# A change to a kernel

A Trainium2 kernel in raw Bass. Each change is traced through the code before it is run; then its result is given, and at the end why.

## The inputs

From the reference program:

~~~python
kernel_name = 'mk_sandwich_d1_jaxref_r8_7b5ef3'
~~~

The reference program's inputs, by name, type and shape:

~~~text
L0_attn_x: float32 [4, 512, 128]
L0_attn_Wq: float32 [128, 128]
L0_attn_bq: float32 [128]
L0_attn_Wk: float32 [128, 128]
L0_attn_bk: float32 [128]
L0_attn_Wv: float32 [128, 128]
L0_attn_bv: float32 [128]
L0_attn_Wo: float32 [128, 128]
L0_attn_bo: float32 [128]
L0_attn_rel_bias: float32 [32, 16]
L0_attn_W1: float32 [128, 128]
L0_attn_b1: float32 [128]
L0_attn_W2: float32 [128, 128]
L0_attn_b2: float32 [128]
L0_ffn_ln_scale: float32 [128]
L0_ffn_ln_bias: float32 [128]
L0_ffn_gate_w: float32 [8, 128]
L0_ffn_Wg: float32 [8, 128, 256]
L0_ffn_Wu: float32 [8, 128, 256]
L0_ffn_Wd: float32 [8, 256, 128]
L0_ffn_sWg: float32 [128, 256]
L0_ffn_sWu: float32 [128, 256]
L0_ffn_sWd: float32 [256, 128]
~~~

## The kernel

This version passes the check below. Parts that the changes do not touch are left out, as marked.

~~~python
from contextlib import ExitStack
import numpy as np
import concourse.bass as bass
from concourse import mybir
ALU = mybir.AluOpType
ACT = mybir.ActivationFunctionType
AX = mybir.AxisListType
F32 = mybir.dt.float32
F32R = mybir.dt.float32r
BF16 = mybir.dt.bfloat16
U32 = mybir.dt.uint32
P = 128
D = 128
NT = 16
NG = 4
HT = 4
G16 = 16
DH = 8
TL = 32
NPOS = G16 * TL
KT = 4
NE = 8
INTER = 256
NX = NE + 1
EPS = 1e-5
STACK = 48
MAXROW = 96
MW = NPOS + 12
NEAR = 1023
LAG_B = 4
LAG_C = 12
def build(nc, x, ident, wq, wk, wv, bq, bk, bvt, wo, bo, w1, b1, w2, b2, relb, onehot,
          lns, lnb, gate, iota8, wexp, out):
    n_step = NT + 4
    biasF = nc.dram_tensor("biasF", [16, 1024], F32, kind="Internal").ap()
    stackQ = nc.dram_tensor("stackQ", [6, DH, G16, NT * P], BF16, kind="Internal").ap()
    stackK = nc.dram_tensor("stackK", [6, DH, G16, NT * P], BF16, kind="Internal").ap()
    attD = nc.dram_tensor("attD", [NT, P, NPOS], F32, kind="Internal").ap()
    relD = nc.dram_tensor("relD", [NG, P, NPOS], F32, kind="Internal").ap()
    with ExitStack() as ctx:
        def sb(name, shape, dt=F32):
            return ctx.enter_context(nc.sbuf_tensor(name, shape, dt))
        def sem(name):
            return ctx.enter_context(nc.semaphore(name))
        bank = [ctx.enter_context(nc.psum_tensor(f"bank{n}", [P, 512], F32)) for n in range(8)]
        score_ps, scoreT_ps = bank[0:2], bank[2:4]
        pv_ps, m0_ps, m1_ps, m2_ps = bank[4:8]
        ident_s = sb("ident_s", [P, P])
# ... lines 49 to 60 left out
        wh = sb("wh", [P, NX, 768], F32R)
        wl = sb("wl", [P, NX, 768], F32R)
        x_s = sb("x_s", [P, NT, D])
        x0b = sb("x0b", [P, NT, D])
# ... lines 65 to 71 left out
        st6 = sb("st6", [P, 4, 6])
        mv4 = sb("mv4", [P, 4, 2])
        ve4 = sb("ve4", [P, 4])
        rs4 = sb("rs4", [P, 4])
        x0g = sb("x0g", [P, 4, D])
        arena = sb("arena", [P, 10752])
# ... lines 78 to 88 left out
        with nc.sbuf_tensor("wraw", [P, NX, 768], F32) as wraw:
            pass
        with ExitStack() as early:
            stQ = [early.enter_context(nc.sbuf_tensor(f"stQ{n}", [P, HT, NPOS], BF16)) for n in range(4)]
            stK = [early.enter_context(nc.sbuf_tensor(f"stK{n}", [P, HT, NPOS], BF16)) for n in range(4)]
        hh = sb("hh", [P, 3, 2, 512], F32R)
        hl = sb("hl", [P, 3, 2, 512], F32R)
# ... lines 96 to 98 left out
        E = arena[:, 0:4096].rearrange("p (r x) -> p r x", r=8)
# ... lines 100 to 115 left out
        mva, mvf, mv1 = sb("mva", [P, 2]), sb("mvf", [P, 2]), sb("mv1", [P, 2])
        rsa, rsf, rst = sb("rsa", [P, 1]), sb("rsf", [P, 1]), sb("rst", [P, 1])
        vfe, v1e = sb("vfe", [P, 1]), sb("v1e", [P, 1])
        nba, nbf, nb1 = sb("nba", [P, 1]), sb("nbf", [P, 1]), sb("nb1", [P, 1])
        sg = arena[:, 0:1024].rearrange("p (a x) -> p a x", a=2)
        hf = arena[:, 1024:2048].rearrange("p (a x) -> p a x", a=2)
        lnu = arena[:, 2048:2560].rearrange("p (t d) -> p t d", t=4)
        o_sb = arena[:, 2560:3072].rearrange("p (t d) -> p t d", t=4)
        m8 = arena[:, 4096:4224].rearrange("p (t e) -> p t e", t=NT)
        ix8 = arena[:, 4224:4352].bitcast(U32).rearrange("p (t e) -> p t e", t=NT)
        ixf = arena[:, 4352:4480].rearrange("p (t e) -> p t e", t=NT)
        lsh = arena[:, 4480:4608].rearrange("p (t e) -> p t e", t=NT)
        msh = arena[:, 4608:4736].rearrange("p (t e) -> p t e", t=NT)
        el = arena[:, 4736:4864].rearrange("p (t e) -> p t e", t=NT)
        em = arena[:, 4864:4992].rearrange("p (t e) -> p t e", t=NT)
        eq = arena[:, 4992:5120].rearrange("p (t e) -> p t e", t=NT)
        W = arena[:, 5120:5248].rearrange("p (t e) -> p t e", t=NT)
        zs, ta, tb = (arena[:, 5248 + 16 * n:5264 + 16 * n] for n in range(3))
        wn = arena[:, 5312:5344].rearrange("p (r t) -> p r t", r=2)
        acc = x0b
        s_pcst = sem("pcst")
        s_perm = sem("perm")
        s_id_in = sem("id_in")
        s_x_in = sem("x_in")
        s_w_in = sem("w_in")
        s_w_att_in = sem("w_att_in")
# ... lines 142 to 225 left out
        s_xlo_done = sem("xlo_done")
        s_lg_mm = sem("lg_mm")
        s_lg_ev = sem("lg_ev")
        s_r_chain = sem("r_chain")
        s_r_exp = sem("r_exp")
        s_r_pow = sem("r_pow")
        s_gu_mm = sem("gu_mm")
        s_sg_done = sem("sg_done")
        s_hf_done = sem("hf_done")
        s_hh_done = sem("hh_done")
        s_hl_done = sem("hl_done")
        s_y_mm = sem("y_mm")
        s_cmb = sem("cmb")
        s_acc_chain = sem("acc_chain")
        s_fin_st = sem("fin_st")
        s_fin_pw = sem("fin_pw")
        s_fin_u = sem("fin_u")
        s_fin_o = sem("fin_o")
        s_out_w = sem("out_w")
        stk_in = [sem(f"stk_in{n}") for n in range(2)]
        def pos(count):
            return not isinstance(count, int) or count > 0
        pads = iter(range(96))
        def settle(ve):
            place = next(pads)
            ve.memset(pad[:, place:place + 1], 0.0)
        def steps(e, body):
            for u in range(4):
                body(0, u, True)
            with e.Fori(1, NG) as i:
                for u in range(4):
                    body(i, u, False)
            for u in range(4):
                body(NG, u, True)
        def groups(e, body):
            body(0)
            with e.Fori(1, NG) as g:
                body(g)
        class Lag:
            def __init__(self, i, u, static, lag):
                q, r = divmod(u - lag, 4)
                self.r, self.par, self.q = r, r % 2, i + q
                self.t = 4 * self.q + r
                self.on = not static or 0 <= self.t < NT
        block = ctx.enter_context(nc.Block())
        @block.sync
        def _(sp):
            sp.dma_start(x_s[:], x.rearrange("(t p) d -> p t d", p=P)).then_inc(s_x_in, 16)
            sp.dma_start(ident_s[:], ident).then_inc(s_id_in, 16)
            for dst, src in ((wq_s, wq), (wk_s, wk), (wv_s, wv), (bq_s, bq), (bk_s, bk), (bv_s, bvt), (bo_s, bo)):
                sp.dma_start(dst[:], src).then_inc(s_w_in, 16)
            sp.dma_start(relb_s[:], relb).then_inc(s_w_att_in, 16)
            sp.dma_start(onehot_s, onehot).then_inc(s_w_att_in, 16)
            for dst, src in ((wo_s, wo), (w1_s, w1), (b1_s, b1), (w2_s, w2), (b2_s, b2), (lns_s, lns), (lnb_s, lnb),
                             (gate_s, gate), (iota_s, iota8)):
                sp.dma_start(dst[:], src).then_inc(s_w_att_in, 16)
            sp.dma_start(wraw[:], wexp).then_inc(s_w_moe_in, 16)
            def write_parts(g):
                for a, dst in ((0, stackQ), (1, stackK)):
                    sp.wait_ge(s_lo0, 2 * g + a + 1)
                    view = dst.rearrange("c d g x -> (d g) c x")[:, :, bass.ds(g * 512, 512)]
                    if a == 0:
                        sp.dma_start(view[:, 0:3, :], parts[:, 0, 0:1, :].to_broadcast([P, 3, 512])).then_inc(s_stk_w, 16)
                        sp.dma_start(view[:, 3:5, :], parts[:, 0, 1:2, :].to_broadcast([P, 2, 512])).then_inc(s_stk_w, 16)
                        sp.dma_start(view[:, 5:6, :], parts[:, 0, 2:3, :]).then_inc(s_stk_w, 16)
                    else:
                        sp.dma_start(view[:, 0:3, :], parts[:, 1, 0:3, :]).then_inc(s_stk_w, 16)
                        sp.dma_start(view[:, 3:5, :], parts[:, 1, 0:2, :]).then_inc(s_stk_w, 16)
                        sp.dma_start(view[:, 5:6, :], parts[:, 1, 0:1, :]).then_inc(s_stk_w, 16)
# ... lines 295 to 298 left out
            def relative_windows(g):
                if pos(g):
                    sp.wait_ge(s_rel_mm, g)
                for g4 in range(4):
                    window = bass.AP(tensor=biasF.tensor, offset=biasF.offset + g4 + g * 4096,
                                     ap=[[G16, TL], [1024, HT], [1, MW]])
                    sp.dma_start(toep[32 * g4:32 * g4 + 32], window).then_inc(s_toep_in, 16)
                sp.wait_ge(s_rel_ev, g + 1)
                sp.dma_start(relD[bass.ds(g, 1)].rearrange("o p x -> (o p) x"), rel_sb).then_inc(s_rel_w, 16)
            groups(sp, relative_windows)
            sp.wait_ge(s_stk_w, 16 * 24)
            sp.wait_ge(s_rel_w, 16 * NG)
            sp.wait_ge(s_rel_mm, NG)
            def load(T):
                t = T.t
                if pos(2 * (t - 1)):
                    sp.wait_ge(s_perm, 2 * (t - 1))
                for dst, src in ((rawQ, stackQ), (rawK, stackK)):
                    sp.dma_start(dst[:, T.par], src.rearrange("c d g x -> (c d) g x")[:, :, bass.ds(t * P, P)]).then_inc(stk_in[T.par], 16)
            def body(i, u, static):
                T = Lag(i, u, static, 0)
                if T.on:
                    load(T)
                T = Lag(i, u, static, 2)
# ... lines 323 to 326 left out
                T = Lag(i, u, static, 3)
                if T.on:
# ... lines 329 to 331 left out
                    for c in (0, DH):
                        src = bass.AP(tensor=attD.tensor, offset=base + c * NPOS, ap=ap)
                        sp.dma_start(nd[:, T.par, c // DH, :], src).then_inc(s_at_in, 16)
                    src = bass.AP(tensor=relD.tensor, offset=relD.offset + T.r * (P * NPOS) + T.q * (DH * NPOS), ap=ap)
                    sp.dma_start(nd[:, T.par, 2, :], src).then_inc(s_at_in, 16)
            steps(sp, body)
            out_v = out.rearrange("(t p) d -> p t d", p=P)
            def store_results(g):
                sp.wait_ge(s_fin_o, g + 1)
                sp.dma_start(out_v[:, bass.ds(g * 4, 4), :], o_sb).then_inc(s_out_w, 16)
            groups(sp, store_results)
            sp.wait_ge(s_out_w, 16 * NG)
        @block.gpsimd
        def _(po):
            po.memset(mhalf[:], -0.5).then_inc(s_pcst, 1)
            po.memset(vap[:, :, :, DH:], 1.0).then_inc(s_pcst, 1)
            po.wait_ge(s_w_in, 16 * 7)
            po.wait_ge(s_pcst, 2)
            def normalised_input(g):
                po.wait_ge(s_ve0, g + 1)
                po.tensor_tensor(rs4[:], ve4[:], mhalf[:, 0:4], ALU.pow).then_inc(s_pw0, 1)
                po.wait_ge(s_ap0, 4 * g + 4)
                with_bias = x0b[:, bass.ds(g * 4, 4), :]
                po.tensor_tensor(with_bias, x0g[:], bo_s[:].rearrange("p (o d) -> p o d", o=1).to_broadcast([P, 4, D]),
                                 ALU.add).then_inc(s_x0b_done, 1)
            groups(po, normalised_input)
            for e in range(NX):
                po.wait_ge(s_wh_done, e + 1)
                po.tensor_tensor(wl[:, e, :], wraw[:, e, :], wh[:, e, :].bitcast(F32), ALU.subtract).then_inc(s_wl_done, 1)
                if e % 2 == 1 and e < 8:
                    g = e // 2
                    po.wait_ge(s_va0, NG)
                    if pos(g):
                        po.wait_ge(s_rel_mm, g)
                    src = va[:].rearrange("p (b r) h d -> p r h b d", r=4)[:, g]
                    po.tensor_copy(vt4, src).then_inc(s_vt_done, 1)
            po.wait_ge(s_wl_done, NX)
            po.wait_ge(s_vt_done, NG)
            for n in range(4):
                po.memset(stK[n][:], 0.0).then_inc(s_zeros_done, 1)
# ... lines 372 to 375 left out
            def body(i, u, static):
                T = Lag(i, u, static, 1)
                if T.on:
                    if pos(4 * (T.t - 1)):
                        po.wait_ge(s_pv_mm, 4 * (T.t - 1))
                    po.tensor_copy(vap[:, T.par, :, 0:DH], va[:, bass.ds(T.t, 1)].rearrange("p o h d -> p (o h) d")).then_inc(s_vap_done, 1)
                F = Lag(i, u, static, 4)
                A = Lag(i, u, static, 3)
                if F.on:
# ... lines 385 to 387 left out
                    po.tensor_tensor(x1_s[:, bass.ds(F.t, 1), :].rearrange("p o d -> p (o d)"), uu[:],
                                     x_s[:, bass.ds(F.t, 1), :].rearrange("p o d -> p (o d)"), ALU.add).then_inc(s_x1_done, 1)
                if F.on:
                    po.wait_ge(s_v1_done, F.t + 1)
# ... lines 392 to 395 left out
                if F.on:
                    po.wait_ge(s_xfT_ev, F.t + 1)
                    po.tensor_tensor(xlo[:, bass.ds(F.t * P, P)], xfT[:, F.par], xhi[:, bass.ds(F.t * P, P)].bitcast(F32),
                                     ALU.subtract).then_inc(s_xlo_done, 1)
                if A.on:
                    po.wait_ge(s_ab_done, A.t + 1)
                    po.tensor_tensor(abb2[:, A.par], ab[:], b2_s[:], ALU.add).then_inc(s_abb_done, 1)
            po.wait_ge(s_w_att_in, 16 * 11)
            steps(po, body)
            po.wait_ge(s_r_chain, 3)
            po.tensor_tensor(tb, ta, mhalf[:], ALU.pow).then_inc(s_r_pow, 1)
            def group(g):
                for n in range(NX):
                    for h in range(2):
                        po.wait_ge(s_hh_done, 18 * g + 2 * n + h + 1)
                        po.tensor_tensor(hl[:, n % 3, h], hf[:, h], hh[:, n % 3, h].bitcast(F32), ALU.subtract).then_inc(s_hl_done, 1)
                po.wait_ge(s_fin_st, 2 * g + 2)
                po.tensor_tensor(rs4[:], ve4[:], mhalf[:, 0:4], ALU.pow).then_inc(s_fin_pw, 1)
                po.wait_ge(s_fin_u, 4 * g + 4)
                if pos(16 * g):
                    po.wait_ge(s_out_w, 16 * g)
                po.tensor_tensor(o_sb, lnu, x1_s[:, bass.ds(g * 4, 4), :], ALU.add).then_inc(s_fin_o, 1)
            group(0)
            with po.Fori(1, NG) as g:
                group(g)
        @block.vector
        def _(ve):
            ve.memset(pv_ps[:], 0.0).then_inc(s_cst, 1)
            ve.wait_ge(s_x_in, 16)
            ve.wait_ge(s_w_in, 16 * 7)
            def split_inputs(g):
                settle(ve)
                for k in range(4):
                    ve.bn_stats(st6[:, k, :], x_s[:, bass.ds(g * 4 + k, 1), :].rearrange("p o d -> p (o d)")).then_inc(s_st0, 1)
                ve.wait_ge(s_st0, 4 * g + 4)
                settle(ve)
                for k in range(4):
                    ve.bn_aggr(mv4[:, k, :], st6[:, k, :]).then_inc(s_mv0, 1)
                ve.wait_ge(s_mv0, 4 * g + 4)
                ve.tensor_scalar(ve4[:], mv4[:, :, 1], EPS, None, ALU.add).then_inc(s_ve0, 1)
                ve.wait_ge(s_pw0, g + 1)
                if pos(g):
# ... lines 438 to 440 left out
                for k in range(4):
                    ve.tensor_scalar(x0g[:, k], x_s[:, bass.ds(g * 4 + k, 1), :].rearrange("p o d -> p (o d)"),
                                     mv4[:, k, 0:1], rs4[:, k:k + 1], ALU.subtract, ALU.mult).then_inc(s_ap0, 1)
                for a in range(2):
                    ve.wait_ge(s_qf0, 4 * g + 2 * a + 2)
                    ve.tensor_tensor(rem[:, a], qf[:, a], parts[:, a, 0], ALU.subtract).then_inc(s_r0, 1)
                    ve.wait_ge(s_r0, 2 * g + a + 1)
                    ve.tensor_copy(parts[:, a, 1], rem[:, a]).then_inc(s_mid0, 1)
                    ve.wait_ge(s_mid0, 2 * g + a + 1)
                    ve.tensor_tensor(parts[:, a, 2], rem[:, a], parts[:, a, 1], ALU.subtract).then_inc(s_lo0, 1)
                ve.wait_ge(s_v_mm, g + 1)
                for kt in range(KT):
                    ve.tensor_tensor(
                        va[:, bass.ds(g * 4, 4), kt::KT, :].rearrange("p t h d -> p (t h) d"),
                        m2_ps[:].rearrange("p (h k d) -> p h k d", h=16, k=KT)[:, :, kt, :],
                        bv_s[:, 8 * kt:8 * kt + 8].rearrange("p (o d) -> p o d", o=1).to_broadcast([P, 16, 8]),
                        ALU.add).then_inc(s_va0, 1)
            groups(ve, split_inputs)
            ve.wait_ge(s_w_att_in, 16 * 11)
            ve.tensor_scalar(gates_s[:], gate_s[:], lns_s[:], None, ALU.mult).then_inc(s_gs_done, 1)
            ve.wait_ge(s_gs_done, 1)
            ve.tensor_copy(gates_h[:], gates_s[:]).then_inc(s_gh_done, 1)
# ... lines 463 to 469 left out
            def body(i, u, static):
                L = Lag(i, u, static, 0)
                C = Lag(i, u, static, 1)
                A = Lag(i, u, static, 3)
                F = Lag(i, u, static, 4)
                for k in range(16):
# ... lines 476 to 483 left out
                    B = Lag(i, u, static, 0 if k >= LAG_B else 1)
# ... lines 485 to 549 left out
            links = [0]
            def link(ins):
                links[0] += 1
                ins.then_inc(s_r_chain, 1)
                ve.wait_ge(s_r_chain, links[0])
            def bc(v):
                return v.rearrange("p (t o) -> p t o", o=1).to_broadcast([P, NT, NE])
# ... lines 557 to 562 left out
            ve.wait_ge(s_lg_mm, 1)
            ve.tensor_tensor(lsh, m1_ps[:, 0:P].rearrange("p (t e) -> p t e", t=NT), bc(tb), ALU.mult).then_inc(s_lg_ev, 1)
            ve.wait_ge(s_lg_ev, 1)
            link(ve.tensor_tensor(logit[:], lsh, cb_s[:].rearrange("p (o e) -> p o e", o=1).to_broadcast([P, NT, NE]), ALU.add))
            for t in range(NT):
# ... lines 568 to 579 left out
            for r in range(2):
                link(ve.tensor_tensor(wn[:, r], em[:, :, r], ta, ALU.mult))
            for r in range(2):
                link(ve.tensor_tensor(eq, iota_s[:].rearrange("p (o e) -> p o e", o=1).to_broadcast([P, NT, NE]),
                                      ixf[:, :, r:r + 1].to_broadcast([P, NT, NE]), ALU.is_equal))
                link(ve.tensor_tensor(W if r == 0 else lsh, eq, bc(wn[:, r]), ALU.mult))
            link(ve.tensor_tensor(W, W, lsh, ALU.add))
            def group(g):
                def combine(n):
                    ve.wait_ge(s_y_mm, 9 * g + n + 1)
                    ys = bank[4 + n % 3][:].rearrange("p (t d) -> p t d", t=4)
                    if n == 0:
                        ve.tensor_copy(acc[:, bass.ds(g * 4, 4), :], ys).then_inc(s_cmb, 4)
                    else:
                        ve.wait_ge(s_cmb, 36 * g + 4 * n)
                        for k in range(4):
                            a = acc[:, bass.ds(g * 4 + k, 1), :].rearrange("p o d -> p (o d)")
                            w = W[:, bass.ds(g * 4 + k, 1), n - 1:n].rearrange("p o e -> p (o e)")
                            ve.scalar_tensor_tensor(out=a, in0=ys[:, k, :], scalar=w, in1=a,
                                                    op0=ALU.mult, op1=ALU.add).then_inc(s_cmb, 1)
                for n in range(NX):
                    for h in range(2):
                        f = 18 * g + 2 * n + h
                        ve.wait_ge(s_sg_done, f + 1)
                        if pos(f - 1):
                            ve.wait_ge(s_hl_done, f - 1)
                        ve.tensor_tensor(hf[:, h], sg[:, h], bank[2 * h + 1][:], ALU.mult).then_inc(s_hf_done, 1)
                    if n > 0:
                        combine(n - 1)
                combine(NX - 1)
                ve.wait_ge(s_cmb, 36 * g + 36)
                settle(ve)
                for k in range(4):
                    ve.bn_stats(st6[:, k, :], acc[:, bass.ds(g * 4 + k, 1), :].rearrange("p o d -> p (o d)")).then_inc(s_acc_chain, 1)
                ve.wait_ge(s_acc_chain, 8 * g + 4)
                settle(ve)
                for k in range(4):
                    ve.bn_aggr(mv4[:, k, :], st6[:, k, :]).then_inc(s_acc_chain, 1)
                ve.wait_ge(s_acc_chain, 8 * g + 8)
                ve.tensor_scalar(ve4[:], mv4[:, :, 1], EPS, None, ALU.add).then_inc(s_fin_st, 2)
                ve.wait_ge(s_fin_pw, g + 1)
                if pos(g):
                    ve.wait_ge(s_fin_o, g)
                for k in range(4):
                    ve.tensor_scalar(lnu[:, k], acc[:, bass.ds(g * 4 + k, 1), :].rearrange("p o d -> p (o d)"),
                                     mv4[:, k, 0:1], rs4[:, k:k + 1], ALU.subtract, ALU.mult).then_inc(s_fin_u, 1)
            group(0)
            with ve.Fori(1, NG) as g:
                group(g)
        @block.scalar
        def _(ac):
            ac.wait_ge(s_w_in, 16 * 7)
            def project_inputs(g):
                ac.wait_ge(s_trT, g + 1)
                if pos(g):
                    ac.wait_ge(s_v_mm, g)
                ac.activation(x0T, m0_ps[:], ACT.Copy).then_inc(s_evT, 1)
                for a, (psq, bias) in enumerate(((bank[0], bq_s), (bank[1], bk_s))):
                    ac.wait_ge(s_q_mm, 2 * g + a + 1)
# ... lines 639 to 645 left out
            for h in range(2):
                ac.wait_ge(s_f_mm, h + 1)
                ac.activation(f_sb[:, 512 * h:512 * h + 512], bank[h][0:16, :], ACT.Copy).then_inc(s_f_ev, 1)
            def relative_evacuation(g):
                ac.wait_ge(s_rel_mm, g + 1)
                if pos(16 * g):
                    ac.wait_ge(s_rel_w, 16 * g)
                ac.activation(rel_sb.rearrange("p (g l) -> p l g", g=G16),
                              pv_ps[:, ::-1].rearrange("p (l g) -> p l g", l=TL), ACT.Copy).then_inc(s_rel_ev, 1)
            groups(ac, relative_evacuation)
            def body(i, u, static):
                A = Lag(i, u, static, 3)
                F = Lag(i, u, static, 4)
                V = Lag(i, u, static, 2)
                for k in range(16):
                    T = Lag(i, u, static, 1 if k >= LAG_C else 2)
# ... lines 662 to 667 left out
                    if k == 1 and F.on:
                        ac.wait_ge(s_abT_mm, F.t + 1)
                        ac.activation(abT[:], m2_ps[:, 0:P], ACT.Copy).then_inc(s_abT_ev, 1)
                    if k == 3 and F.on:
                        ac.wait_ge(s_ff1_mm, F.t + 1)
                        ac.activation(ff1[:], m2_ps[:, 0:P], ACT.Identity, bias=b1_s[:]).then_inc(s_ff1_ev, 1)
                    if k == 8 and F.on:
                        ac.wait_ge(s_nf_done, F.t + 1)
# ... lines 676 to 683 left out
                    if k == 15 and V.on:
                        ac.wait_ge(s_pv_mm, 4 * V.t + 4)
                        if pos(16 * V.t):
                            ac.wait_ge(s_at_w, 16 * V.t)
                        ac.activation(pv_sb[:].rearrange("p g l -> p (g l)"), pv_ps[:], ACT.Copy).then_inc(s_pv_ev, 1)
                        ac.wait_ge(s_pv_ev, V.t + 1)
                        ac.dma_start(attD[bass.ds(V.t, 1)].rearrange("o p x -> (o p) x"),
                                     pv_sb[:].rearrange("p g l -> p (g l)")).then_inc(s_at_w, 16)
                    if k == 15 and F.on:
                        ac.wait_ge(s_xfT_mm, F.t + 1)
                        ac.activation(xhi[:, bass.ds(F.t * P, P)], m0_ps[:, 0:P], ACT.Copy).then_inc(s_xhi_ev, 1)
                        ac.activation(xfT[:, F.par], m0_ps[:, 0:P], ACT.Copy).then_inc(s_xfT_ev, 1)
            ac.wait_ge(s_w_att_in, 16 * 11)
            steps(ac, body)
            ac.wait_ge(s_r_chain, 8)
            ac.activation(el, lsh, ACT.Exp).then_inc(s_r_exp, 1)
            ac.activation(em, msh, ACT.Exp).then_inc(s_r_exp, 1)
            def group(g):
                for n in range(NX):
                    for h in range(2):
                        f = 18 * g + 2 * n + h
                        ac.wait_ge(s_gu_mm, f + 1)
                        if pos(f - 1):
                            ac.wait_ge(s_hf_done, f - 1)
                        ac.activation(sg[:, h], bank[2 * h][:], ACT.Silu).then_inc(s_sg_done, 1)
                    for h in range(2):
                        f = 18 * g + 2 * n + h
                        ac.wait_ge(s_hf_done, f + 1)
                        if pos(9 * g + n - 2):
                            ac.wait_ge(s_y_mm, 9 * g + n - 2)
                        ac.activation(hh[:, n % 3, h], hf[:, h], ACT.Copy).then_inc(s_hh_done, 1)
            group(0)
            with ac.Fori(1, NG) as g:
                group(g)
        @block.tensor
        def _(pe):
            pe.wait_ge(s_id_in, 16)
            pe.wait_ge(s_w_in, 16 * 7)
            def transpose_and_project(g):
                pe.wait_ge(s_ap0, 4 * g + 4)
                if pos(g):
                    pe.wait_ge(s_evT, g)
                for k in range(4):
                    tr = pe.transpose(m0_ps[:, k * P:(k + 1) * P], x0g[:, k], ident_s[:])
                tr.then_inc(s_trT, 1)
                pe.wait_ge(s_evT, g + 1)
                if pos(4 * g):
                    pe.wait_ge(s_qf0, 4 * g)
                pe.matmul(bank[0][:], wq_s[:], x0T, start=True, stop=True).then_inc(s_q_mm, 1)
                pe.matmul(bank[1][:], wk_s[:], x0T, start=True, stop=True).then_inc(s_q_mm, 1)
                if pos(4 * g):
                    pe.wait_ge(s_va0, 4 * g)
                for h in range(16):
                    for g4 in range(4):
                        mm = pe.matmul(m2_ps[32 * g4:32 * g4 + 32, TL * h:TL * h + 32], x0T[:, TL * h:TL * h + 32],
                                       wv_s[:, 32 * g4:32 * g4 + 32], start=True, stop=True)
                mm.then_inc(s_v_mm, 1)
            groups(pe, transpose_and_project)
            pe.wait_ge(s_w_att_in, 16 * 11)
            pe.wait_ge(s_qf0, 16)
            for h in range(2):
                pe.matmul(bank[h][0:16, :], relb_s[:], onehot_s[:, 512 * h:512 * h + 512], start=True, stop=True).then_inc(s_f_mm, 1)
            pe.wait_ge(s_va0, 16)
            pe.matmul(m1_ps[:, 0:NE], lnb_s[:].to_broadcast([P, P]), gate_s[:], start=True, stop=True).then_inc(s_cb_mm, 1)
            pe.wait_ge(s_cst, 1)
            def relative_products(g):
                pe.wait_ge(s_vt_done, g + 1)
                pe.wait_ge(s_toep_in, 64 * g + 64)
                if pos(g):
                    pe.wait_ge(s_rel_ev, g)
                for kt in range(KT):
                    for j in range(HT):
                        mm = pe.matmul(pv_ps[32 * j:32 * j + 32, :], vt4[:, KT * j + kt].rearrange("p b d -> p (b d)"),
                                       toep[:, j, 4 * kt:4 * kt + NPOS], start=(kt == 0), stop=(kt == KT - 1))
                mm.then_inc(s_rel_mm, 1)
            groups(pe, relative_products)
            pe.wait_ge(s_rel_ev, NG)
            pe.wait_ge(s_f_ev, 2)
            pe.wait_ge(s_cb_done, 1)
            def body(i, u, static):
                M = Lag(i, u, static, 1)
                A = Lag(i, u, static, 3)
                F = Lag(i, u, static, 4)
                for k in range(16):
# ... lines 768 to 794 left out
                    B = Lag(i, u, static, 0 if k >= LAG_B else 1)
                    if B.on:
# ... lines 797 to 802 left out
                        pe.matmul(score_ps[k % 2][:], stQ[B.r][0:MAXROW, j, P * qt:P * qt + P],
                                  stK[B.r][0:MAXROW, j, :], start=True, stop=True).then_inc(s_s_mm, 1)
                    T = Lag(i, u, static, 1 if k >= LAG_C else 2)
                    if T.on:
# ... lines 807 to 812 left out
                        pe.matmul(scoreT_ps[k % 2][:], stK[T.r][:, j, P * kt:P * kt + P],
                                  stQ[T.r][:, j, :], start=True, stop=True).then_inc(s_st_mm, 1)
                    if k % 4 == 2:
                        V = Lag(i, u, static, 2)
                        if V.on:
# ... lines 818 to 823 left out
                            for j in range(HT):
                                mm = pe.matmul(pv_ps[32 * j:32 * j + 16, :], vap[:, V.par, KT * j + kt, :], E[:, (4 * kt + j) % 8],
                                               start=(kt == 0), stop=(kt == KT - 1))
                            mm.then_inc(s_pv_mm, 1)
            steps(pe, body)
            pe.wait_ge(s_xlo_done, NT)
            pe.wait_ge(s_gl_done, 1)
            pe.wait_ge(s_y_done, NT)
            for t in range(NT):
                tile, lg = slice(t * P, t * P + P), m1_ps[:, t * NE:t * NE + NE]
                pe.matmul(lg, xlo[:, tile], gates_h[:], start=True, stop=False)
                pe.matmul(lg, xhi[:, tile], gates_l[:], start=False, stop=False)
                mm = pe.matmul(lg, xhi[:, tile], gates_h[:], start=False, stop=True)
            mm.then_inc(s_lg_mm, 1)
            pe.wait_ge(s_wl_done, NX)
            order = [NE] + list(range(NE))
            def gate_up(g, n, q=0):
                e = order[n]
                xh, xl = xhi[:, bass.ds(g * 512, 512)], xlo[:, bass.ds(g * 512, 512)]
                for h in range(2):
                    if pos(18 * g + 2 * n + h - 1):
                        pe.wait_ge(s_hf_done, 18 * g + 2 * n + h - 1)
                    for b in range(2):
                        c = 256 * b + 128 * h
                        pe.matmul(bank[2 * h + b][:], wh[:, e, c:c + P], xl, start=True, stop=False)
                        pe.matmul(bank[2 * h + b][:], wl[:, e, c:c + P], xh, start=False, stop=False)
                        mm = pe.matmul(bank[2 * h + b][:], wh[:, e, c:c + P], xh, start=False, stop=True)
                    mm.then_inc(s_gu_mm, 1)
            def down(g, n):
                e = order[n]
                pe.wait_ge(s_hl_done, 18 * g + 2 * n + 2)
                pe.wait_ge(s_lg_ev, 1)
                if pos(36 * g + 4 * (n - 2)):
                    pe.wait_ge(s_cmb, 36 * g + 4 * (n - 2))
                ys = bank[4 + n % 3][:].rearrange("p (t d) -> p t d", t=4)
                for k in range(4):
                    for h in range(2):
                        w = slice(512 + 128 * h, 640 + 128 * h)
                        s = slice(k * P, k * P + P)
                        pe.matmul(ys[:, k], hl[:, n % 3, h, s], wh[:, e, w], start=(h == 0), stop=False)
                        pe.matmul(ys[:, k], hh[:, n % 3, h, s], wl[:, e, w], start=False, stop=False)
                        mm = pe.matmul(ys[:, k], hh[:, n % 3, h, s], wh[:, e, w], start=False, stop=(h == 1))
                mm.then_inc(s_y_mm, 1)
            def group(g, last):
                for n in range(NX):
                    if n + 1 < NX:
                        gate_up(g, n + 1)
                    elif not last:
                        gate_up(g + 1, 0)
                    down(g, n)
            gate_up(0, 0)
            group(0, False)
            with pe.Fori(1, NG - 1) as g:
                group(g, False)
            group(NG - 1, True)
def first_distances():
    return [0, 1, 2, 3, 4, 5, 6, 7, 8, 12, 16, 23, 32, 46, 64, 91]
def kernel(**inp):
    import concourse.bacc as bacc
    from concourse.bass_utils import run_bass_kernel_spmd
    a = {k: np.asarray(v) for k, v in inp.items()}
    A = {k[len("L0_attn_"):]: v for k, v in a.items() if k.startswith("L0_attn_")}
    M = {k[len("L0_ffn_"):]: v for k, v in a.items() if k.startswith("L0_ffn_")}
    def by_feature(w):
        return w.reshape((G16, DH) + w.shape[1:]).swapaxes(0, 1).reshape(w.shape)
    def by_quadrant(w):
        return w.reshape(w.shape[:-1] + (KT, 4, DH)).swapaxes(-3, -2).reshape(w.shape)
    experts = np.concatenate([
        np.concatenate([M["Wg"], M["sWg"][None]]).transpose(1, 0, 2),
        np.concatenate([M["Wu"], M["sWu"][None]]).transpose(1, 0, 2),
        np.concatenate([M["Wd"], M["sWd"][None]]).reshape(NX, 2, P, D).transpose(2, 0, 1, 3).reshape(P, NX, 2 * D),
    ], axis=2)
    dist = np.arange(511, -512, -1)
    side = np.searchsorted(first_distances(), np.abs(dist), side="right") - 1
    bucket = side + 16 * (dist > 0)
    onehot = np.zeros((32, 1024), np.float32)
    onehot[bucket, np.arange(NEAR)] = 1.0
    def rows(v):
        return np.broadcast_to(v[None, :], (P, v.size))
    arrays = {
        "x": A["x"].reshape(NT * P, D), "ident": np.eye(P, dtype=np.float32),
        "wq": by_feature(A["Wq"]).T, "wk": by_feature(A["Wk"]).T, "wv": by_quadrant(A["Wv"].T),
        "bq": by_feature(A["bq"])[:, None], "bk": by_feature(A["bk"])[:, None],
        "bvt": np.repeat(by_quadrant(A["bv"]).reshape(4, TL), TL, axis=0),
        "wo": by_feature(A["Wo"].T), "bo": rows(A["bo"]), "w1": A["W1"].T, "b1": A["b1"][:, None], "w2": A["W2"].T, "b2": rows(A["b2"]),
        "relb": A["rel_bias"], "onehot": onehot,
        "lns": M["ln_scale"][:, None], "lnb": M["ln_bias"][:, None], "gate": M["gate_w"].T,
        "iota8": rows(np.arange(NE, dtype=np.float32)), "wexp": experts,
    }
    nc = bacc.Bacc("TRN2", target_bir_lowering=False, num_devices=1)
    feeds, aps = {}, []
    for name, v in arrays.items():
        feeds["in_" + name] = np.ascontiguousarray(v)
        aps.append(nc.dram_tensor("in_" + name, v.shape, mybir.dt.from_np(v.dtype), kind="ExternalInput").ap())
    out = nc.dram_tensor("out_x", [NT * P, D], F32, kind="ExternalOutput").ap()
    build(nc, *aps, out)
    r = run_bass_kernel_spmd(nc, [feeds], core_ids=[0])
    return r.results[0]["out_x"].reshape(NG, 512, D)
~~~

## The check

Each version is built for the chip and then run in the instruction-level simulator with its race detector on. The run must end, and the outputs must be finite and agree with the reference within bounds. A version can fail by a data race, a semaphore race, a deadlock, NaN or inf, wrong values, a read of memory that it has not written, or a refusal by the build. The simulator fills memory that was never written with NaN and refuses most reads of bytes that still belong to an earlier tile.

## Change 1, to the kernel above

~~~diff
--- before.py
+++ after.py
@@ -36,6 +36,7 @@
     stackQ = nc.dram_tensor("stackQ", [6, DH, G16, NT * P], BF16, kind="Internal").ap()
     stackK = nc.dram_tensor("stackK", [6, DH, G16, NT * P], BF16, kind="Internal").ap()
     attD = nc.dram_tensor("attD", [NT, P, NPOS], F32, kind="Internal").ap()
+    weightD = nc.dram_tensor("weightD", [NT, NE, P], F32, kind="Internal").ap()
     relD = nc.dram_tensor("relD", [NG, P, NPOS], F32, kind="Internal").ap()
     with ExitStack() as ctx:
         def sb(name, shape, dt=F32):
@@ -119,8 +120,12 @@
         nba, nbf, nb1 = sb("nba", [P, 1]), sb("nbf", [P, 1]), sb("nb1", [P, 1])
         sg = arena[:, 0:1024].rearrange("p (a x) -> p a x", a=2)
         hf = arena[:, 1024:2048].rearrange("p (a x) -> p a x", a=2)
-        lnu = arena[:, 2048:2560].rearrange("p (t d) -> p t d", t=4)
-        o_sb = arena[:, 2560:3072].rearrange("p (t d) -> p t d", t=4)
+        hw = arena[:, 2048:3072].rearrange("p (a x) -> p a x", a=2)
+        lnu = arena[:, 3072:3584].rearrange("p (t d) -> p t d", t=4)
+        o_sb = arena[:, 3584:4096].rearrange("p (t d) -> p t d", t=4)
+        wT_s = arena[:, 5376:5504]
+        wb = arena[:, 5504:5504 + NX * 512].rearrange("p (n x) -> p n x", n=NX)
+        yT_s = arena[:, 10112:10624]
         m8 = arena[:, 4096:4224].rearrange("p (t e) -> p t e", t=NT)
         ix8 = arena[:, 4224:4352].bitcast(U32).rearrange("p (t e) -> p t e", t=NT)
         ixf = arena[:, 4352:4480].rearrange("p (t e) -> p t e", t=NT)
@@ -132,7 +137,6 @@
         W = arena[:, 5120:5248].rearrange("p (t e) -> p t e", t=NT)
         zs, ta, tb = (arena[:, 5248 + 16 * n:5264 + 16 * n] for n in range(3))
         wn = arena[:, 5312:5344].rearrange("p (r t) -> p r t", r=2)
-        acc = x0b
         s_pcst = sem("pcst")
         s_perm = sem("perm")
         s_id_in = sem("id_in")
@@ -229,13 +233,21 @@
         s_r_chain = sem("r_chain")
         s_r_exp = sem("r_exp")
         s_r_pow = sem("r_pow")
+        s_W_done = sem("W_done")
+        s_wT_mm = sem("wT_mm")
+        s_wT_ev = sem("wT_ev")
+        s_w_w = sem("w_w")
+        s_wb_in = sem("wb_in")
+        s_wb_ones = sem("wb_ones")
         s_gu_mm = sem("gu_mm")
         s_sg_done = sem("sg_done")
         s_hf_done = sem("hf_done")
+        s_hw_done = sem("hw_done")
         s_hh_done = sem("hh_done")
         s_hl_done = sem("hl_done")
         s_y_mm = sem("y_mm")
-        s_cmb = sem("cmb")
+        s_yT_ev = sem("yT_ev")
+        s_yT_mm = sem("yT_mm")
         s_acc_chain = sem("acc_chain")
         s_fin_st = sem("fin_st")
         s_fin_pw = sem("fin_pw")
@@ -335,11 +347,27 @@
                     src = bass.AP(tensor=relD.tensor, offset=relD.offset + T.r * (P * NPOS) + T.q * (DH * NPOS), ap=ap)
                     sp.dma_start(nd[:, T.par, 2, :], src).then_inc(s_at_in, 16)
             steps(sp, body)
+            sp.wait_ge(s_wT_ev, 1)
+            sp.dma_start(weightD.rearrange("t e p -> (t e) p"), wT_s).then_inc(s_w_w, 16)
+            sp.wait_ge(s_w_w, 16)
             out_v = out.rearrange("(t p) d -> p t d", p=P)
             def store_results(g):
                 sp.wait_ge(s_fin_o, g + 1)
                 sp.dma_start(out_v[:, bass.ds(g * 4, 4), :], o_sb).then_inc(s_out_w, 16)
-            groups(sp, store_results)
+            def group(g, tail):
+                for n in range(1, NX):
+                    if tail:
+                        if pos(18 * (g - 1) + 2 * n + 2):
+                            sp.wait_ge(s_hw_done, 18 * (g - 1) + 2 * n + 2)
+                    src = bass.AP(tensor=weightD.tensor, offset=weightD.offset + g * (4 * NE * P) + (n - 1) * P,
+                                  ap=[[0, P], [NE * P, 4], [1, P]])
+                    sp.dma_start(wb[:, n].rearrange("p (t x) -> p t x", t=4), src).then_inc(s_wb_in, 16)
+                if tail:
+                    store_results(g - 1)
+            group(0, False)
+            with sp.Fori(1, NG) as g:
+                group(g, True)
+            store_results(NG - 1)
             sp.wait_ge(s_out_w, 16 * NG)
         @block.gpsimd
         def _(po):
@@ -404,20 +432,30 @@
             steps(po, body)
             po.wait_ge(s_r_chain, 3)
             po.tensor_tensor(tb, ta, mhalf[:], ALU.pow).then_inc(s_r_pow, 1)
-            def group(g):
-                for n in range(NX):
-                    for h in range(2):
-                        po.wait_ge(s_hh_done, 18 * g + 2 * n + h + 1)
-                        po.tensor_tensor(hl[:, n % 3, h], hf[:, h], hh[:, n % 3, h].bitcast(F32), ALU.subtract).then_inc(s_hl_done, 1)
-                po.wait_ge(s_fin_st, 2 * g + 2)
+            def low_parts(g, n):
+                for h in range(2):
+                    po.wait_ge(s_hh_done, 18 * g + 2 * n + h + 1)
+                    po.tensor_tensor(hl[:, n % 3, h], hw[:, h], hh[:, n % 3, h].bitcast(F32), ALU.subtract).then_inc(s_hl_done, 1)
+            def rescale(g):
+                po.wait_ge(s_fin_st, g + 1)
                 po.tensor_tensor(rs4[:], ve4[:], mhalf[:, 0:4], ALU.pow).then_inc(s_fin_pw, 1)
+            def add_x1(g):
                 po.wait_ge(s_fin_u, 4 * g + 4)
                 if pos(16 * g):
                     po.wait_ge(s_out_w, 16 * g)
                 po.tensor_tensor(o_sb, lnu, x1_s[:, bass.ds(g * 4, 4), :], ALU.add).then_inc(s_fin_o, 1)
-            group(0)
+            def group(g, tail):
+                for n in range(NX):
+                    low_parts(g, n)
+                    if tail and n == 4:
+                        rescale(g - 1)
+                    if tail and n == 6:
+                        add_x1(g - 1)
+            group(0, False)
             with po.Fori(1, NG) as g:
-                group(g)
+                group(g, True)
+            rescale(NG - 1)
+            add_x1(NG - 1)
         @block.vector
         def _(ve):
             ve.memset(pv_ps[:], 0.0).then_inc(s_cst, 1)
@@ -583,49 +621,53 @@
                 link(ve.tensor_tensor(eq, iota_s[:].rearrange("p (o e) -> p o e", o=1).to_broadcast([P, NT, NE]),
                                       ixf[:, :, r:r + 1].to_broadcast([P, NT, NE]), ALU.is_equal))
                 link(ve.tensor_tensor(W if r == 0 else lsh, eq, bc(wn[:, r]), ALU.mult))
-            link(ve.tensor_tensor(W, W, lsh, ALU.add))
-            def group(g):
-                def combine(n):
-                    ve.wait_ge(s_y_mm, 9 * g + n + 1)
-                    ys = bank[4 + n % 3][:].rearrange("p (t d) -> p t d", t=4)
-                    if n == 0:
-                        ve.tensor_copy(acc[:, bass.ds(g * 4, 4), :], ys).then_inc(s_cmb, 4)
-                    else:
-                        ve.wait_ge(s_cmb, 36 * g + 4 * n)
-                        for k in range(4):
-                            a = acc[:, bass.ds(g * 4 + k, 1), :].rearrange("p o d -> p (o d)")
-                            w = W[:, bass.ds(g * 4 + k, 1), n - 1:n].rearrange("p o e -> p (o e)")
-                            ve.scalar_tensor_tensor(out=a, in0=ys[:, k, :], scalar=w, in1=a,
-                                                    op0=ALU.mult, op1=ALU.add).then_inc(s_cmb, 1)
-                for n in range(NX):
-                    for h in range(2):
-                        f = 18 * g + 2 * n + h
-                        ve.wait_ge(s_sg_done, f + 1)
-                        if pos(f - 1):
-                            ve.wait_ge(s_hl_done, f - 1)
-                        ve.tensor_tensor(hf[:, h], sg[:, h], bank[2 * h + 1][:], ALU.mult).then_inc(s_hf_done, 1)
+            ve.tensor_tensor(W, W, lsh, ALU.add).then_inc(s_W_done, 1)
+            ve.memset(wb[:, 0], 1.0).then_inc(s_wb_ones, 1)
+            ve.wait_ge(s_wb_ones, 1)
+            def hidden(g, n):
+                for h in range(2):
+                    f = 18 * g + 2 * n + h
+                    ve.wait_ge(s_sg_done, f + 1)
+                    if pos(f - 1):
+                        ve.wait_ge(s_hw_done, f - 1)
+                    ve.tensor_tensor(hf[:, h], sg[:, h], bank[2 * h + 1][:], ALU.mult).then_inc(s_hf_done, 1)
+                    ve.wait_ge(s_hf_done, f + 1)
+                    if pos(f - 1):
+                        ve.wait_ge(s_hl_done, f - 1)
                     if n > 0:
-                        combine(n - 1)
-                combine(NX - 1)
-                ve.wait_ge(s_cmb, 36 * g + 36)
+                        ve.wait_ge(s_wb_in, 16 * (8 * g + n))
+                    ve.tensor_tensor(hw[:, h], hf[:, h], wb[:, n], ALU.mult).then_inc(s_hw_done, 1)
+            y_ps = m1_ps[:].rearrange("p (t d) -> p t d", t=4)
+            def statistics(g):
+                ve.wait_ge(s_yT_mm, g + 1)
                 settle(ve)
                 for k in range(4):
-                    ve.bn_stats(st6[:, k, :], acc[:, bass.ds(g * 4 + k, 1), :].rearrange("p o d -> p (o d)")).then_inc(s_acc_chain, 1)
+                    ve.bn_stats(st6[:, k, :], y_ps[:, k]).then_inc(s_acc_chain, 1)
                 ve.wait_ge(s_acc_chain, 8 * g + 4)
                 settle(ve)
                 for k in range(4):
                     ve.bn_aggr(mv4[:, k, :], st6[:, k, :]).then_inc(s_acc_chain, 1)
                 ve.wait_ge(s_acc_chain, 8 * g + 8)
-                ve.tensor_scalar(ve4[:], mv4[:, :, 1], EPS, None, ALU.add).then_inc(s_fin_st, 2)
+                ve.tensor_scalar(ve4[:], mv4[:, :, 1], EPS, None, ALU.add).then_inc(s_fin_st, 1)
+            def normalise(g):
                 ve.wait_ge(s_fin_pw, g + 1)
                 if pos(g):
                     ve.wait_ge(s_fin_o, g)
                 for k in range(4):
-                    ve.tensor_scalar(lnu[:, k], acc[:, bass.ds(g * 4 + k, 1), :].rearrange("p o d -> p (o d)"),
-                                     mv4[:, k, 0:1], rs4[:, k:k + 1], ALU.subtract, ALU.mult).then_inc(s_fin_u, 1)
-            group(0)
+                    ve.tensor_scalar(lnu[:, k], y_ps[:, k], mv4[:, k, 0:1], rs4[:, k:k + 1],
+                                     ALU.subtract, ALU.mult).then_inc(s_fin_u, 1)
+            def group(g, tail):
+                for n in range(NX):
+                    hidden(g, n)
+                    if tail and n == 3:
+                        statistics(g - 1)
+                    if tail and n == 5:
+                        normalise(g - 1)
+            group(0, False)
             with ve.Fori(1, NG) as g:
-                group(g)
+                group(g, True)
+            statistics(NG - 1)
+            normalise(NG - 1)
         @block.scalar
         def _(ac):
             ac.wait_ge(s_w_in, 16 * 7)
@@ -698,7 +740,14 @@
             ac.wait_ge(s_r_chain, 8)
             ac.activation(el, lsh, ACT.Exp).then_inc(s_r_exp, 1)
             ac.activation(em, msh, ACT.Exp).then_inc(s_r_exp, 1)
-            def group(g):
+            ac.wait_ge(s_wT_mm, 1)
+            ac.activation(wT_s, m2_ps[:, 0:P], ACT.Copy).then_inc(s_wT_ev, 1)
+            def sums_out(g):
+                ac.wait_ge(s_y_mm, 9 * g + 9)
+                if pos(g):
+                    ac.wait_ge(s_yT_mm, g)
+                ac.activation(yT_s, pv_ps[:], ACT.Copy).then_inc(s_yT_ev, 1)
+            def group(g, tail):
                 for n in range(NX):
                     for h in range(2):
                         f = 18 * g + 2 * n + h
@@ -708,13 +757,16 @@
                         ac.activation(sg[:, h], bank[2 * h][:], ACT.Silu).then_inc(s_sg_done, 1)
                     for h in range(2):
                         f = 18 * g + 2 * n + h
-                        ac.wait_ge(s_hf_done, f + 1)
+                        ac.wait_ge(s_hw_done, f + 1)
                         if pos(9 * g + n - 2):
                             ac.wait_ge(s_y_mm, 9 * g + n - 2)
-                        ac.activation(hh[:, n % 3, h], hf[:, h], ACT.Copy).then_inc(s_hh_done, 1)
-            group(0)
+                        ac.activation(hh[:, n % 3, h], hw[:, h], ACT.Copy).then_inc(s_hh_done, 1)
+                    if tail and n == 1:
+                        sums_out(g - 1)
+            group(0, False)
             with ac.Fori(1, NG) as g:
-                group(g)
+                group(g, True)
+            sums_out(NG - 1)
         @block.tensor
         def _(pe):
             pe.wait_ge(s_id_in, 16)
@@ -837,7 +889,7 @@
             mm.then_inc(s_lg_mm, 1)
             pe.wait_ge(s_wl_done, NX)
             order = [NE] + list(range(NE))
-            def gate_up(g, n, q=0):
+            def gate_up(g, n):
                 e = order[n]
                 xh, xl = xhi[:, bass.ds(g * 512, 512)], xlo[:, bass.ds(g * 512, 512)]
                 for h in range(2):
@@ -852,30 +904,40 @@
             def down(g, n):
                 e = order[n]
                 pe.wait_ge(s_hl_done, 18 * g + 2 * n + 2)
-                pe.wait_ge(s_lg_ev, 1)
-                if pos(36 * g + 4 * (n - 2)):
-                    pe.wait_ge(s_cmb, 36 * g + 4 * (n - 2))
-                ys = bank[4 + n % 3][:].rearrange("p (t d) -> p t d", t=4)
+                if n == 0:
+                    if pos(g):
+                        pe.wait_ge(s_yT_ev, g)
+                for h in range(2):
+                    w = slice(512 + 128 * h, 640 + 128 * h)
+                    pe.matmul(pv_ps[:], wh[:, e, w], hl[:, n % 3, h], start=(n == 0 and h == 0), stop=False)
+                    pe.matmul(pv_ps[:], wl[:, e, w], hh[:, n % 3, h], start=False, stop=False)
+                    mm = pe.matmul(pv_ps[:], wh[:, e, w], hh[:, n % 3, h], start=False, stop=(n == NX - 1 and h == 1))
+                mm.then_inc(s_y_mm, 1)
+            def sums_back(g):
+                pe.wait_ge(s_yT_ev, g + 1)
+                if pos(4 * g):
+                    pe.wait_ge(s_fin_u, 4 * g)
                 for k in range(4):
-                    for h in range(2):
-                        w = slice(512 + 128 * h, 640 + 128 * h)
-                        s = slice(k * P, k * P + P)
-                        pe.matmul(ys[:, k], hl[:, n % 3, h, s], wh[:, e, w], start=(h == 0), stop=False)
-                        pe.matmul(ys[:, k], hh[:, n % 3, h, s], wl[:, e, w], start=False, stop=False)
-                        mm = pe.matmul(ys[:, k], hh[:, n % 3, h, s], wh[:, e, w], start=False, stop=(h == 1))
-                mm.then_inc(s_y_mm, 1)
-            def group(g, last):
+                    tr = pe.transpose(m1_ps[:, k * P:(k + 1) * P], yT_s[:, k * P:(k + 1) * P], ident_s[:])
+                tr.then_inc(s_yT_mm, 1)
+            def group(g, tail):
                 for n in range(NX):
-                    if n + 1 < NX:
-                        gate_up(g, n + 1)
-                    elif not last:
-                        gate_up(g + 1, 0)
-                    down(g, n)
-            gate_up(0, 0)
+                    gate_up(g, n)
+                    if not tail and n == 0:
+                        pe.wait_ge(s_W_done, 1)
+                        pe.transpose(m2_ps[:, 0:P], W.rearrange("p t e -> p (t e)"), ident_s[:]).then_inc(s_wT_mm, 1)
+                    if n >= 2:
+                        down(g, n - 2)
+                    elif tail:
+                        down(g - 1, n + NX - 2)
+                    if tail and n == 2:
+                        sums_back(g - 1)
             group(0, False)
-            with pe.Fori(1, NG - 1) as g:
-                group(g, False)
-            group(NG - 1, True)
+            with pe.Fori(1, NG) as g:
+                group(g, True)
+            down(NG - 1, NX - 2)
+            down(NG - 1, NX - 1)
+            sums_back(NG - 1)
 def first_distances():
     return [0, 1, 2, 3, 4, 5, 6, 7, 8, 12, 16, 23, 32, 46, 64, 91]
 def kernel(**inp):
~~~

### Trace

1. The diff in order.
- `weightD`: a new DRAM tensor [16, 8, 128].
- Arena: `hw` 2048:3072, `lnu` 3072:3584, `o_sb` 3584:4096, `wT_s` 5376:5504, `wb` 5504:10112, `yT_s` 10112:10624. `acc` goes.
- Semaphores: nine new ones, among them `s_wb_in`, `s_hw_done`, `s_yT_ev` and `s_yT_mm`. `s_cmb` goes.
- sync: writes `weightD`, loads eight broadcast rows of `wb` per group, stores one group late.
- gpsimd: `hl` is taken from `hw`; the final rescale and add move into the next group.
- vector: `hidden` adds `hw = hf * wb`; `combine` goes; statistics read `m1_ps` (bank 6).
- scalar: evacuates `m2_ps` to `wT_s` and `pv_ps` to `yT_s`; `hh` comes from `hw`.
- tensor: `down` accumulates all nine experts in `pv_ps` (bank 4); transposes go to banks 7 and 6.

2. Do the arena slices fit? `wb` has 9*512 = 4608 columns and ends at 10112; `yT_s` ends at 10624, below 10752. `wn` ends at 5344, before `wT_s`. `lnu` and `o_sb` end at 4096, where `m8` starts. Nothing printed overlaps among the final-phase names. Some arena aliases are left out. Attention users of these bytes lie behind `pe.wait_ge(s_xlo_done, NT)`, `pe.wait_ge(s_y_done, NT)` and vector's wait on `s_lg_mm`, as far as the printed lines show.

3. Is the weight path right? `W` is [p, (t e)], so its transpose has row t*8+e and column p. That matches `weightD.rearrange("t e p -> (t e) p")`. The load at group g, expert n-1 starts at g*4096 + (n-1)*128 and steps 1024 over four token tiles. Position 0 uses the memset ones and `order[0] = NE`, the shared expert. The DRAM write is awaited in full: `sp.wait_ge(s_w_w, 16)` has one DMA behind it. The values agree.

4. Is the new accumulation right? `wh[:, e, w]` is a [128, 128] stationary part with D as columns; `hl` and `hh` are [128, 512] moving operands. The output is [128, 512] fp32, exactly one bank. The start flag is set only for n=0, h=0, and six matmuls per expert follow. No other matmul writes bank 4 meanwhile. Transposing four blocks with `ident_s` restores token rows. Weighting the hidden values before the down projection is linear and equals the removed combine.

5. Are `hf`, `hw`, `hh` and `hl` protected? At f=5, `hf[:,1]` waits for `s_hw_done` 4, which covers index 3, its former reader. `hw[:,1]` waits for `s_hl_done` 4, covering gpsimd's index 3 and, through it, scalar's index 3. `hh` at n=3 waits for `s_y_mm` 1, the end of `down(0,0)`, which used slot 0. At g=1, n=0 it waits for 7, covering position 6, slot 0 again. `hl` follows `hh`. All closed.

6. Can the late tail deadlock? For g=1: tensor issues `gate_up(1,0)`, `down(0,7)`, `gate_up(1,1)`, `down(0,8)`, `gate_up(1,2)`. `down(1,0)` then waits for `s_yT_ev` 1, which scalar makes after position 1 once `s_y_mm` is 9. Tensor can reach 9 without it. `sums_back(0)` follows, vector's statistics come after position 3, gpsimd's rescale after `low_parts(1,4)`, normalise after position 5, the add after position 6. Vector's position 5 needs low parts of position 4, issued before rescale. Sync stores group 0 after loads that wait only on group 0's `s_hw_done`. No cycle appears.

7. PSUM and small buffers: bank 6 is rewritten in `sums_back(1)` after `s_fin_u` 4, the last read by `normalise(0)`. `yT_s` is rewritten after `s_yT_mm`. Bank 4 is restarted after `s_yT_ev`. Bank 7 is transposed once and evacuated after `s_wT_mm`. `bn_stats` and `tensor_scalar` on vector may read PSUM with one PSUM tensor input. `ve4` is rewritten after `s_fin_pw`; `rs4` after gpsimd itself waited for `s_fin_u`. `s_fin_st` now rises by 1, and its wait is g+1: consistent.

8. Does `s_wb_in` name one DMA per wait? In group 0 the loop runs n=1 to 8 and, with `tail` False, has no wait between issues:
`sp.dma_start(wb[:, n]..., src).then_inc(s_wb_in, 16)`.
All eight can be in flight at once on one semaphore. Vector waits part way through the batch:
`ve.wait_ge(s_wb_in, 16 * (8 * g + n))`, that is 16 for n=1, 32 for n=2, up to 128 for n=8.
The Trainium skill (DMA: Bandwidth & Descriptors) states that a DMA's 16 increments come from engines that finish independently and that completion is not FIFO per issuing engine. Two DMAs in flight on one semaphore can therefore make up the count before the earlier one landed. Value 16 may be, say, 12 increments of the n=1 load and 4 of the n=2 load.

9. Does another wait close this? Vector's own preceding waits in `hidden` are `s_sg_done`, `s_hw_done`, `s_hf_done` and `s_hl_done`; none concerns the DMA. Sync does not wait on `s_wb_in` at all. Only n=8, at 128, counts the whole batch. In group 1 the `s_hw_done` waits concern group 0's reads; all of them can already hold when sync reaches the loads. With 18*0+2*1+2 = 4 for n=1 and 6 for n=2, loads may also be spaced by vector's progress, yet the earlier load's completion is still not awaited before the next issue. So nothing closes it.

10. How do the printed waits elsewhere compare? `s_w_in` is waited at 16*7 and `s_w_att_in` at 16*11, whole batches. `s_toep_in` is waited at 64*g+64, again a whole batch, and the next batch waits for `s_rel_mm`. The raw stacks, two loads ahead, have `stk_in[T.par]`, one semaphore per slot. `s_wb_in` is the printed stream with intermediate waits over several outstanding loads. The `s_at_in` waits are left out and settle nothing.

11. Weighing: layout, values, slots and tail order close on printed lines. The open fault is the wait at 16*(8g+n) on a shared DMA semaphore, first met at g=0, n=1. It exists in the program on every schedule, though the data may land in time, so values would probably stay right. The forecast is a semaphore race; the remaining doubt is whether loads on one queue are treated by the detector as completing in order. A data race on `wb` would be its companion.

Verdict before the run: it fails with a semaphore race (chance of passing: 21 in 100).

### Result

The version failed with a semaphore race.

~~~text
SemaphoreRace: DVE (I-2033) waits for semaphore $200 wb_in >= 16, which can be met by SP (I-354) (incremented it to 16) and also by SP (I-361) (incremented it to 128): on hardware the wait may pass after either.
~~~

## Trying a fix

Step 8 found this. Vector waits for `wb_in >= 16` at group 0, `n` 1, while the loads I-354 and I-361 share that semaphore; the eight loads of the batch raise it to 128. The wait must count a whole batch.

~~~diff
--- before.py
+++ after.py
@@ -635,6 +635,6 @@
                     if pos(f - 1):
                         ve.wait_ge(s_hl_done, f - 1)
-                    if n > 0:
-                        ve.wait_ge(s_wb_in, 16 * (8 * g + n))
+                    if n == 1:
+                        ve.wait_ge(s_wb_in, 128 * g + 128)
                     ve.tensor_tensor(hw[:, h], hf[:, h], wb[:, n], ALU.mult).then_inc(s_hw_done, 1)
             y_ps = m1_ps[:].rearrange("p (t d) -> p t d", t=4)
~~~

The wait at position 1 counts all eight loads. The next group's first load waits for `s_hw_done` 18*g+4, which vector raises only after that wait, so batches cannot mix. No cycle arises: the last load of a batch needs 18*g, reached before vector enters group g. Later positions are covered by the same wait in vector's order. The remaining risk is a fault in the delayed tail or an unprinted arena alias. Chance of passing: 86 in 100.

The patched version passed the check.

The run confirms the patch and shows no second fault; it was not run on a chip. The patch cures the race, but adds more order than the data need: the products at position 1 (expert 0) now wait for the rows of all eight experts, so their overlap with the later loads is given up. "The wait must count a whole batch" is too strong: a semaphore per row, as `stk_in` has per slot, would also do.

## Why change 1 failed

The Trainium skill's page "DMA: Bandwidth & Descriptors" gives the rule: completion is not FIFO per issuing engine, and two DMAs in flight on one semaphore can fill a count before the earlier one has landed. Before the change no DMA brought the routing weights: vector read them from `W`, which it had written itself, and each `link` waited on `s_r_chain`. A chip could be harmed: `hf` could be multiplied by bytes of `wb` not yet landed (not run); the page reports stale partitions on trn2 from this pattern.

The trace in hindsight. The forecast of the trace was right, and step 8 decided it. False in step 9: "Only n=8, at 128, counts the whole batch". Group 1's n=1 load may be issued once `s_hw_done` is 4, so it and some of the loads after it can be in flight while vector waits for 128 at n=8 of group 0, and their increments can help to fill that count. In the patched version vector waits for 128 at n=1, before it can bring `s_hw_done` to 4, so the same number is safe there. Step 9 is right that an earlier load is not awaited before the next issue. The doubt in step 11, whether one queue's loads count as completing in order, is settled: the checker does not assume so. Step 2 rested on left-out arena aliases, and step 10 left `s_at_in` open; neither bears on the verdict.

To carry over. When a change issues several DMAs on one semaphore without waiting between them, check that every wait counts the whole outstanding batch, and that each later increment of the semaphore is ordered after that wait or after the increments it counts. To wait for one load of the batch, give each load in flight its own semaphore.
